# A change to a kernel

A Trainium2 kernel in raw Bass. Each change is traced through the code before it is run; then its result is given, and at the end why.

## The inputs

From the reference program:

~~~python
kernel_name = 'mk_gnn_ffn_d1_gnn_r8_d09e81'
~~~

The reference program's inputs, by name, type and shape:

~~~text
x: float32 [384, 1024]
src: int32 [6144]
dst: int32 [6144]
edge_type_5: int32 [6144]
L0_gnn_edge_type_weights: float32 [4]
L0_gnn_wq: float32 [1024, 1024]
L0_gnn_bq: float32 [1024]
L0_gnn_wk: float32 [1024, 1024]
L0_gnn_bk: float32 [1024]
L0_gnn_wv: float32 [1024, 1024]
L0_gnn_bv: float32 [1024]
L0_gnn_wiq: float32 [1024, 1024]
L0_gnn_biq: float32 [1024]
L0_gnn_wik: float32 [1024, 1024]
L0_gnn_bik: float32 [1024]
L0_gnn_wiv: float32 [1024, 1024]
L0_gnn_biv: float32 [1024]
L0_gnn_wo: float32 [1024, 1024]
L0_gnn_bo: float32 [1024]
L0_ffn_ln_g: float32 [1024]
L0_ffn_ln_b: float32 [1024]
L0_ffn_router_w: float32 [1024, 8]
L0_ffn_eg: float32 [8, 1024]
L0_ffn_eb: float32 [8, 1024]
L0_ffn_W1: float32 [8, 1024, 512]
L0_ffn_b1: float32 [8, 512]
L0_ffn_W2: float32 [8, 1024, 512]
L0_ffn_b2: float32 [8, 512]
L0_ffn_Wo: float32 [8, 512, 1024]
L0_ffn_bo: float32 [8, 1024]
~~~

## The kernel

This version passes the check below. Parts that the changes do not touch are left out, as marked.

~~~python
from contextlib import ExitStack, contextmanager
import numpy as np
import concourse.bass as bass
from concourse import mybir
from concourse.alu_op_type import AluOpType as ALU
F32 = mybir.dt.float32
F32R = mybir.dt.float32r
F16 = mybir.dt.float16
I32 = mybir.dt.int32
U32 = mybir.dt.uint32
ACT = mybir.ActivationFunctionType
AX = mybir.AxisListType.X
P = 128
N = 384
NT = N // P
D = 1024
KT = D // P
HEADS = 16
HD = D // HEADS
EDGES = 6144
EG = EDGES // P
NE = 8
# ... lines 23 to 28 left out
CW = 512
CE = CK * CW
GNN_CHUNKS = 7 * 4
EXP_CHUNKS = 6
CAP = P
# ... lines 34 to 36 left out
def expert_order():
    order = []
    for e in range(NE + 1):
        if e < NE:
            order += [(e, 0), (e, 1), (e, 2), (e, 3)]
        if e > 0:
# ... lines 43 to 49 stand in the diff
LNB_FREE = OUT_LAST + 8
XF_FREE = LNB_FREE + 1
UP_LAST = CHUNKS - 5
SLOT = [c % 3 for c in range(OUT_LAST)] + [4] + [(3, 0, 1, 2, 4)[j % 5] for j in range(len(EXPERT_ORDER))]
# ... lines 54 to 62 stand in the diff
    return max((p for p in range(c) if RAW[p] == RAW[c]), default=None)
def raw_loads(c):
    return sum(1 for p in range(c + 1) if RAW[p] == RAW[c])
def gnn_ffn(nc, x, src, dst, ety, srcb, dstb, ew, wg, bcols, bo, lng, lnb, lnbc_in, rw, egc, ebc, wf, b1, b2, be, out):
    ctx = ExitStack()
    with ctx:
        def sem(name):
            return ctx.enter_context(nc.semaphore(name))
        def psum(name, shape, dt=F32):
            return ctx.enter_context(nc.psum_tensor(name, shape, dt))
        def sb(stack, name, shape, dt):
            return stack.enter_context(nc.sbuf_tensor(name, shape, dt))
        raw = sb(ctx, "raw", [P, 3, CE], F32)
        hi = [sb(ctx, f"hi{s}", [P, CE], F32R) for s in range(3)]
        lo = [sb(ctx, f"lo{s}", [P, CE], F32R) for s in range(3)]
# ... lines 78 to 80 left out
        gnn = ExitStack()
        with gnn:
# ... lines 83 to 86 left out
            v_hi = sb(gnn, "v_hi", [P, NT, D], F32R)
            v_lo = sb(gnn, "v_lo", [P, NT, D], F32R)
            mask8 = sb(gnn, "mask8", [P, NT, N], F32)
            with ExitStack() as early:
                xin = sb(early, "xin", [P, NT, D], F32)
                src_i = sb(early, "src_i", [P, 2, PIECE * P], I32)
                dst_i = sb(early, "dst_i", [P, 2, PIECE * P], I32)
                keyb = sb(early, "keyb", [P, PIECE * P], F32)
                eqt = sb(early, "eqt", [P, 2, WIN * P], F32)
# ... lines 96 to 108 left out
        with ExitStack() as ffn:
            xres = sb(ffn, "xres", [P, NT, D], F32)
            raw5 = sb(ffn, "raw5", [P, CE], F32)
            lngb, lnbb = raw5[:, 0:D], raw5[:, D:2 * D]
            x2sg = sb(ffn, "x2sg", [P, 2 * CW], F32)
            x2c, sg, bob = x2sg[:, 0:CW], x2sg[:, CW:2 * CW], x2sg[:, 0:D]
            with ExitStack() as last:
                yg = sb(last, "yg", [P, 2 * NT, D], F32)
            xg = sb(ffn, "xg", [P, 2, D], F32)
            xg_hi = sb(ffn, "xg_hi", [P, 2, KT, P], F32R)
            xg_lo = sb(ffn, "xg_lo", [P, 2, KT, P], F32R)
            hi.append(sb(ffn, "hi3", [P, CE], F32R))
            lo.append(sb(ffn, "lo3", [P, CE], F32R))
# ... lines 122 to 131 stand in the diff
            xf, u = xfb[:, 0:NT, :], xfb[:, NT, :]
            brow = sb(ffn, "brow", [48, 2 * D], F32R)
            with ExitStack() as router:
                xft = sb(router, "xft", [P, KT, P], F32)
            raws += [raw5[:, :], xfb[:, NT - 1:NT + 1, :].rearrange("p a d -> p (a d)")]
            hh = sb(ffn, "hh", [P, CW], F32)
            with ExitStack() as router2:
# ... lines 139 to 141 left out
            rws = sb(ffn, "rws", [P, KT, NE], F32)
# ... lines 143 to 146 left out
            r3 = sb(ffn, "r3", [P, 10, NT], F32)
# ... lines 148 to 153 left out
            most = sb(ffn, "most", [P, 1], I32)
            over_cols = sb(ffn, "over_cols", [P, 2, KT], F32)
            lnbc, bw = over_cols[:, 0, :], over_cols[:, 1, :]
            rows_u = sb(ffn, "rows_u", [P, 2, NT], U32)
# ... lines 158 to 160 left out
        zbuf = nc.dram_tensor("z_rows", (N, D), F32, kind="Internal").ap()
        ybuf = nc.dram_tensor("y_rows", (LAST[0] * CAP, D), F32, kind="Internal").ap()
        mbuf = nc.dram_tensor("mask_rows", (N * N + WIN * P, 1), F32, kind="Internal").ap()
        mask_rows = mbuf[0:N * N, :].rearrange("(t p j) o -> p t (j o)", t=NT, p=P)
        ps = psum("ps", [P, 8, CW])
# ... lines 166 to 172 stand in the diff
        stats_ready, rstd_ready, pool_chain = sem("stats_ready"), sem("rstd_ready"), sem("pool_chain")
        normed, x_turned, x_hi, x_lo = sem("normed"), sem("x_turned"), sem("x_hi"), sem("x_lo")
        dve_chain, act_chain = sem("dve_chain"), sem("act_chain")
        bank_hi, group_evacuated = sem("bank_hi"), sem("group_evacuated")
        types_ready, base_filled, base_ready, base_stored = sem("types_ready"), sem("base_filled"), sem("base_ready"), sem("base_stored")
        places_ready, scattered, mask_in = sem("places_ready"), sem("scattered"), sem("mask_in")
        score_ready, score_max, exp_done, normalised = (
            sem("score_ready"), sem("score_max"), sem("exp_done"), sem("normalised"))
        first_inverse, first_normalised = sem("first_inverse"), sem("first_normalised")
        p_turned, at_hi_done, at_lo_done = sem("p_turned"), sem("at_hi_done"), sem("at_lo_done")
        o_ready, o_hi_done, o_lo_done = sem("o_ready"), sem("o_hi_done"), sem("o_lo_done")
        proj_ready, resid_in = sem("proj_ready"), sem("resid_in")
        stored = sem("stored")
        ffn_in, rows_in, ffn_consts, rows_ready = sem("ffn_in"), sem("rows_in"), sem("ffn_consts"), sem("rows_ready")
        resid_ready, var_ready, fr_ready, z_ready = sem("resid_ready"), sem("var_ready"), sem("fr_ready"), sem("z_ready")
        xf_turned, xft_ready, logits_ready, z_stored = sem("xf_turned"), sem("xft_ready"), sem("logits_ready"), sem("z_stored")
        gap_ready, gates_ready, sel_ready, pos_ready = sem("gap_ready"), sem("gates_ready"), sem("sel_ready"), sem("pos_ready")
        slot_oh_ready, tok_summed, tok_ready, rows_u_ready = sem("slot_oh_ready"), sem("tok_summed"), sem("tok_ready"), sem("rows_u_ready")
# ... lines 191 to 198 stand in the diff
        slot_gates, y_half, y_hi_done, y_lo_done = sem("slot_gates"), sem("y_half"), sem("y_hi_done"), sem("y_lo_done")
        rows_scaled, tile_added, last_summed, out_ready = sem("rows_scaled"), sem("tile_added"), sem("last_summed"), sem("out_ready")
# ... lines 201 to 207 stand in the diff
        def f0(e):
            return GNN_CHUNKS + 6 * e - 2
        def up_chunks(e):
            return f0(e) + (2 if e == 0 else 0)
# ... lines 212 to 223 left out
        last_rows = raws[RAW[UP_LAST]][:, 0:2 * NT * P].rearrange("p (e t s) -> p e t s", e=2, t=NT)
        last_slots = hi[SLOT[UP_LAST]][:, D:D + 2 * NT * P].rearrange("p (e t s) -> p e t s", e=2, t=NT)
        y_hi = [hi[SLOT[c]][:, 0:D] for c in (UP_LAST, UP_LAST + 1)]
        y_lo = [lo[SLOT[c]][:, 0:D] for c in (UP_LAST, UP_LAST + 1)]
        slot_gate = r3[:, 7, 0:2]
        lg, eq, ranked, oh1, gates, oh2, pos, tmp, posm, over_gate = (r8[:, j, :, :] for j in range(10))
# ... lines 230 to 235 left out
        def x_bank(t, half):
            return B[4 * half + t]
# ... lines 238 to 244 stand in the diff
            tokens = engine.value_load(most[0:1, 0:1])
            with engine.If(tokens > CAP):
                with engine.Fori(0, NE) as e:
                    yield e
                if at_end is not None:
                    engine.wait_ge(*at_end)
        block = ctx.enter_context(nc.Block())
        @block.sync
        def _(sp):
            xv = x.rearrange("(t p) d -> p t d", p=P)
            for t in range(NT):
                sp.dma_start(xin[:, t, :], xv[:, t, :]).then_inc(x_in[t], 16)
            def load(c):
                if raw_before(c) is not None:
                    wait_lo(sp, raw_before(c))
                srcw = wg[c] if c < GNN_CHUNKS else wf[EXPERT_ORDER[c - GNN_CHUNKS][0], EXPERT_ORDER[c - GNN_CHUNKS][1]]
                sp.dma_start(raws[RAW[c]], srcw).then_inc(raw_ready[RAW[c]], 16)
            for c in range(GNN_CHUNKS + 2):
                load(c)
                if c == 3:
                    sp.wait_ge(base_ready, 1)
                    sp.dma_start(mask_rows, mask8[:, :, :]).then_inc(base_stored, 16)
            sp.wait_ge(score_ready, NT * HEADS)
            for t in range(NT):
                sp.dma_start(xres[:, t, :], xv[:, t, :]).then_inc(resid_in, 16)
            for a, b in ((bob, bo), (lngb, lng), (lnbb, lnb)):
                sp.dma_start(a, b.partition_broadcast(P)).then_inc(resid_in, 16)
            for a, b in ((rws[:, :, :], rw), (lnbc, lnbc_in), (egb[:, 0, :, :], egc), (egb[:, 1, :, :], ebc)):
                sp.dma_start(a, b).then_inc(ffn_in, 16)
            sp.wait_ge(rows_in, 1)
# ... lines 275 to 286 stand in the diff
            stores = 0
            for c in range(LNB_FREE, CHUNKS):
                if stores < LAST[0] and c == min(f0(stores + 2) + 8, CHUNKS - 1):
                    y_store(stores, stores % 2)
                    stores += 1
                if c == XF_FREE:
                    sp.wait_ge(sel_set, 1)
                load(c)
            with crowded(sp, at_end=(over_added, NE * (NT - 1))) as e:
                sp.wait_ge(over_expert, e + 1)
                sp.wait_ge(over_sel, e + 1)
                for j in range(EXP_CHUNKS):
                    if j >= 3:
                        sp.wait_ge(over_w_lo, e * EXP_CHUNKS + (j - 2))
                    sp.dma_start(raws[j % 3], wf[bass.ds(e, 1), j].rearrange("o p c -> (o p) c")).then_inc(over_raw[j % 3], 16)
                for j, a in enumerate((egc, ebc)):
                    sp.dma_start(over_cols[:, j, :], a[:, bass.ds(e, 1), :].rearrange("p o k -> p (o k)")).then_inc(over_cols_in, 16)
                for t in range(1, NT):
                    if t > 1:
                        sp.wait_ge(over_turned, e * (NT - 1) + (t - 1))
                    sp.dma_start(xg[:, 1, :], zbuf[t * P:(t + 1) * P, :]).then_inc(over_z_in, 16)
            for n in range(2 * NT):
                rows, cut = slice(n % NT * P, (n % NT + 1) * P), slice(n // NT * CW, (n // NT + 1) * CW)
                sp.wait_ge(out_ready, n + 1)
                sp.dma_start(out[rows, cut], xres[:, n % NT, cut]).then_inc(stored, 16)
            sp.wait_ge(stored, 16 * 2 * NT)
        @block.gpsimd
        def _(pool):
            chain = [0]
            def link(ins):
                chain[0] += 1
                ins.then_inc(pool_chain, 1)
                pool.wait_ge(pool_chain, chain[0])
# ... lines 320 to 359 left out
            pool.iota(r8[:, 11, :, :], pattern=[[0, NT], [CAP, NE]], base=0, channel_multiplier=0,
                      allow_small_or_imprecise_dtypes=True).then_inc(ffn_consts, 1)
            for h in range(HEADS):
                pool.wait_ge(first_inverse, h + 1)
                pool.tensor_scalar(pr[:, h % 2, 0, :], pr[:, h % 2, 0, :], rinv[:, h % 2, 0:1], None,
                                   ALU.mult).then_inc(first_normalised, 1)
            def add_bias(t):
                pool.tensor_tensor(xres[:, t, :], xres[:, t, :], bob, ALU.add).then_inc(resid_ready, 1)
# ... lines 368 to 370 left out
            pool.memset(brow_f[:, :], 0.0).then_inc(rows_in, 1)
            for t in range(1, NT):
                add_bias(t)
            for t in range(NT):
                pool.wait_ge(var_ready, 2 * t + 1)
                pool.tensor_tensor(fr[:, t, 4:5], fr[:, t, 0:1], halfneg, ALU.pow).then_inc(fr_ready, 1)
# ... lines 377 to 385 stand in the diff
                                        in_offset=bass.IndirectOffsetOnAxis(ap=rows_u[:, j, t:t + 1], axis=0)).then_inc(y_rows_in[j][t], 16)
            def gather_tokens(e, par):
                pool.indirect_dma_start(out=xg[:, par, :], out_offset=None, in_=zbuf[:, :],
                                        in_offset=bass.IndirectOffsetOnAxis(ap=slot_tok[:, e:e + 1], axis=0)).then_inc(gathered[par], 16)
# ... lines 390 to 400 left out
            for e in range(NE):
# ... lines 402 to 404 left out
                if e == NE - 1:
                    pool.wait_ge(rows_u_ready, 1)
                    pool.wait_ge(y_stored[0], 16 * 3)
# ... lines 408 to 416 stand in the diff
                        gather_rows(n)
                    for n in (4, 5):
                        t, j = GATHERS[n]
                        pool.wait_ge(rows_scaled, n - 3)
                        ins = pool.tensor_tensor(xres[:, t, :], xres[:, t, :], yg[:, YG_SLOT[n], :], ALU.add)
# ... lines 422 to 424 left out
                if 1 <= e < NE - 2:
                    pool.wait_ge(chunk_used, f0(e) + 5)
                    select(e + 2, (e + 2) % 3)
        @block.scalar
        def _(act):
            for j, a in enumerate((src, dst, ety)):
# ... lines 431 to 438 left out
            def split_hi(c):
                act.wait_ge(raw_ready[RAW[c]], 16 * raw_loads(c))
                if before(c):
                    act.wait_ge(chunk_used, before(c))
                act.activation(hi[SLOT[c]][:, :], raws[RAW[c]], ACT.Copy).then_inc(hi_done, 1)
            chain = [0]
            def link(ins):
                chain[0] += 1
                ins.then_inc(act_chain, 1)
                act.wait_ge(act_chain, chain[0])
# ... lines 449 to 484 left out
            for h in range(HEADS + 2):
                if h >= 2:
                    o, rows = h - 2, slice(HD * (h % 2), HD * (h % 2) + HD)
# ... lines 488 to 499 left out
            split_hi(GNN_CHUNKS)
# ... lines 501 to 511 left out
            act.activation(r3[:, 8, :], r3[:, 7, :], ACT.Sigmoid)
            act.activation(r3[:, 9, :], r3[:, 7, :], ACT.Sigmoid, scale=-1.0).then_inc(gates_ready, 1)
            def scale_tokens(e, par):
                for a in range(2):
                    if e == 0 and a == 1:
                        act.wait_ge(dve_scaled, 1)
                        act.sem_inc(xg_scaled, 1)
                        act.activation(xg_hi[:, par, 4:8, :].rearrange("p k n -> p (k n)"), xg[:, par, CW:D], ACT.Copy).then_inc(xg_hi_done, 1)
# ... lines 520 to 522 left out
                        ins = act.activation(xg[:, par, k * P:(k + 1) * P], B[5 + a][:, (k % 4) * P:(k % 4 + 1) * P],
                                             ACT.Identity, scale=egb[:, 0, e, k:k + 1], bias=egb[:, 1, e, k:k + 1])
                    ins.then_inc(xg_scaled, 1)
# ... lines 526 to 534 stand in the diff
            scale_tokens(0, 0)
            for e in range(NE):
                nxt = [k if FIRST <= k < CHUNKS else None for k in range(f0(e) + 3, f0(e) + 9)]
                if e:
                    turned_hi(e - 1, (e - 1) % 2)
# ... lines 540 to 546 stand in the diff
                    if k:
                        split_hi(k)
            turned_hi(NE - 1, (NE - 1) % 2)
# ... lines 550 to 556 left out
            act.wait_ge(most_ready, 1)
            for n in (4, 5):
                t, j = GATHERS[n]
                act.wait_ge(y_rows_in[j][t], 16)
                act.activation(yg[:, YG_SLOT[n], :], yg[:, YG_SLOT[n], :], ACT.Copy, scale=r3[:, 8 + j, t:t + 1]).then_inc(rows_scaled, 1)
# ... lines 562 to 566 left out
            with crowded(act) as e:
                act.wait_ge(over_expert, e + 1)
                for j in range(EXP_CHUNKS):
                    act.wait_ge(over_raw[j % 3], e * 32 + 16 * (j // 3 + 1))
                    act.activation(hi[j][:, :], raws[j % 3], ACT.Copy).then_inc(over_w_hi, 1)
                act.wait_ge(over_cols_in, e * 32 + 32)
                for t in range(1, NT):
                    step = e * (NT - 1) + t
                    act.wait_ge(over_turned, step)
                    for k in range(KT):
                        ins = act.activation(xg[:, 0, k * P:(k + 1) * P], B[5 + k // 4][:, (k % 4) * P:(k % 4 + 1) * P],
                                             ACT.Identity, scale=over_cols[:, 0, k:k + 1], bias=over_cols[:, 1, k:k + 1])
                    ins.then_inc(over_scaled, 1)
# ... lines 580 to 586 stand in the diff
        def _(dve):
            chain = [0]
            def link(ins):
                chain[0] += 1
                ins.then_inc(dve_chain, 1)
                dve.wait_ge(dve_chain, chain[0])
            def split_lo(c):
                dve.wait_ge(hi_done, c + 1)
                dve.tensor_tensor(lo[SLOT[c]][:, :], raws[RAW[c]], f32(hi[SLOT[c]][:, :]), ALU.subtract).then_inc(lo_done, 1)
# ... lines 596 to 600 left out
            def x_norm(t):
                dve.wait_ge(rstd_ready, t + 1)
                dve.tensor_scalar(xin[:, t, :], xin[:, t, :], mv[:, t, 0:1], rs[:, 3 + t:4 + t], ALU.subtract, ALU.mult).then_inc(normed, 1)
            def x_rest(n):
                half, t = X_HALVES[n]
                dve.wait_ge(x_hi, n + 1)
                cut = (slice(None), slice(CK * half, CK * (half + 1)), slice(t * P, (t + 1) * P))
                dve.tensor_tensor(xt_lo[cut], x_bank(t, half).rearrange("p (k n) -> p k n", k=CK),
                                  f32(xt_hi[cut]), ALU.subtract).then_inc(x_lo, 1)
# ... lines 610 to 615 left out
            split_lo(0)
            for n in range(2 * NT):
                x_rest(n)
            split_lo(1)
            def evac(i):
                m, h = HALVES[i]
                group = i
                n0 = sum(NT if NAMES[HALVES[j][0]] == "v2" else 4 for j in range(i))
                if NAMES[m] == "v2":
                    for t in range(NT):
                        dve.wait_ge(bank_hi, n0 + t + 1)
                        cut = (slice(None), t, slice(h * CW, (h + 1) * CW))
                        ins = dve.tensor_tensor(v_lo[cut], banks(group)[t][:, :], f32(v_hi[cut]), ALU.subtract)
# ... lines 629 to 661 left out
            def duplicates(q):
# ... lines 663 to 677 left out
                dve.tensor_tensor(bits[:, 1, part], colf[:, 2, part], colf[:, 3, part], ALU.add).then_inc(places_ready, 1)
# ... lines 679 to 687 left out
            def maxima(h):
                if h >= 2:
                    dve.wait_ge(p_turned, NT * (h - 1))
                for i in range(NT):
                    dve.wait_ge(score_ready, NT * h + i + 1)
                    dve.tensor_tensor_reduce(out=pr[:, h % 2, i, :], in0=B[i][:, 0:N], in1=mask8[:, i, :],
                                             scale=-SCALE8, scalar=BIG, op0=ALU.add, op1=ALU.min,
                                             accum_out=negmax[:, h % 2, i:i + 1]).then_inc(score_max, 1)
            def normalise(h):
                dve.wait_ge(exp_done, NT * (h + 1))
                link(dve.reciprocal(rinv[:, h % 2, 1:NT], rsum[:, h % 2, 1:NT]))
                for i in range(1, NT):
                    dve.tensor_scalar(pr[:, h % 2, i, :], pr[:, h % 2, i, :], rinv[:, h % 2, i:i + 1], None,
                                      ALU.mult).then_inc(normalised, 1)
# ... lines 702 to 707 left out
            for h in range(HEADS + 2):
                if h + 1 < HEADS:
                    maxima(h + 1)
                if h >= 2:
                    o, rows = h - 2, slice(HD * (h % 2), HD * (h % 2) + HD)
                    dve.wait_ge(o_hi_done, o + 1)
                    dve.scalar_tensor_tensor(out=t_lo[rows, o // 2, :], in0=B[6 + h % 2][rows, 0:N],
                                             scalar=gbias[rows, 1, o // 2:o // 2 + 1], in1=f32(t_hi[rows, o // 2, :]),
                                             op0=ALU.add, op1=ALU.subtract).then_inc(o_lo_done, 1)
                if h == 3:
                    split_lo(OUT_LAST - 1)
                if h < HEADS:
                    for j in range(NT):
# ... lines 721 to 723 left out
                        dve.tensor_tensor(at_lo[:, h % 2, j, :], B[3 + j][:, 0:N], f32(at_hi[:, h % 2, j, :]),
                                          ALU.subtract).then_inc(at_lo_done, 1)
                if h + 1 < HEADS:
# ... lines 727 to 736 stand in the diff
                link(ins)
                link(dve.bn_aggr(to, stat.rearrange("p a b -> p (a b)")))
            def centre(t, h):
                cut = slice(h * CW, (h + 1) * CW)
                dve.scalar_tensor_tensor(out=u[:, cut], in0=xres[:, t, cut], scalar=fmv[:, t, 0:1], in1=lngb[:, cut],
                                         op0=ALU.subtract, op1=ALU.mult).then_inc(u_ready, 1)
            def scale_logits(t):
                link(dve.scalar_tensor_tensor(out=lg[:, t, :], in0=LOGITS[t], scalar=fr[:, t, 4:5], in1=bw,
                                              op0=ALU.mult, op1=ALU.add))
            for t in range(NT):
                dve.wait_ge(resid_ready, t + 1)
                for h in range(2):
                    cut = slice(h * CW, (h + 1) * CW)
                    dve.wait_ge(proj_ready, 2 * t + h + 1)
                    link(dve.tensor_tensor(xres[:, t, cut], xres[:, t, cut], B[2 * t + h], ALU.add))
# ... lines 752 to 755 left out
                    dve.wait_ge(xf_turned, 2 * t)
                centre(t, 0)
# ... lines 758 to 763 stand in the diff
                                              op0=ALU.mult, op1=ALU.add))
# ... lines 765 to 776 stand in the diff
                return v.unsqueeze(2).to_broadcast([P, NT, NE])
            def largest(values, top, onehot):
                link(dve.tensor_reduce(top, values, AX, ALU.max))
                link(dve.tensor_tensor(eq, values, wide(top), ALU.is_equal))
                link(dve.tensor_tensor(ranked, eq, order, ALU.mult))
                link(dve.tensor_reduce(mx, ranked, AX, ALU.max))
                link(dve.tensor_tensor(onehot, ranked, wide(mx), ALU.is_equal))
            dve.wait_ge(ffn_consts, 6)
            dve.wait_ge(logits_ready, NT)
            scale_logits(NT - 1)
            largest(lg, m1, oh1)
            link(dve.scalar_tensor_tensor(out=gates, in0=oh1, scalar=NEG, in1=lg, op0=ALU.mult, op1=ALU.add))
            largest(gates, m2, oh2)
            dve.tensor_tensor(sel16[:, :, :], oh1, oh2, ALU.add).then_inc(sel_ready, 1)
            dve.tensor_tensor(r3[:, 7, :], m1, m2, ALU.subtract).then_inc(gap_ready, 1)
            dve.wait_ge(sel_ready, 1)
            link(dve.tensor_scalar(tmp, sel16[:, :, :], -1024.0, 1024.0, ALU.mult, ALU.add))
            dve.wait_ge(pos_ready, 1)
            link(dve.tensor_copy(pos, B[3][:, 0:NT * NE].rearrange("p (t e) -> p t e", t=NT)))
            link(dve.tensor_tensor(posm, pos, tmp, ALU.add))
            for e in range(NE):
                for t in range(NT):
                    ins = dve.tensor_scalar(slot_oh[:, e, t, :], slots16[:, :], posm[:, t, e:e + 1], None, ALU.is_equal)
                ins.then_inc(slot_oh_ready, 1)
# ... lines 801 to 828 stand in the diff
                    dve.wait_ge(xg_hi_done, 2 * e + a + 1)
                    dve.tensor_tensor(xg_lo[:, par, half, :].rearrange("p k n -> p (k n)"), xg[:, par, a * CW:(a + 1) * CW],
                                      f32(xg_hi[:, par, half, :]).rearrange("p k n -> p (k n)"), ALU.subtract).then_inc(xg_lo_done, 1)
            def hidden_lo(e, par):
                dve.wait_ge(ht_hi_done, e + 1)
                dve.tensor_tensor(ht_lo[:, par, :, :].rearrange("p k n -> p (k n)"), B[2],
                                  f32(ht_hi[:, par, :, :]).rearrange("p k n -> p (k n)"), ALU.subtract).then_inc(ht_lo_done, 1)
            def store_y(e, par):
                dve.wait_ge(chunk_used, f0(e + 1) + 6 if e < NE - 1 else CHUNKS)
# ... lines 838 to 842 left out
            for k in range(4, 8):
                ins = dve.tensor_scalar(xg[:, 0, k * P:(k + 1) * P], B[6][:, (k % 4) * P:(k % 4 + 1) * P],
                                        egb[:, 0, 0, k:k + 1], egb[:, 1, 0, k:k + 1], ALU.mult, ALU.add)
            ins.then_inc(dve_scaled, 1)
            tokens_lo(0, 0)
# ... lines 848 to 854 stand in the diff
                    store_y(e - 2, e % 2)
                if nxt[0]:
                    split_lo(nxt[0])
                if e == NE - 1:
                    wait_lo(dve, UP_LAST)
                    for j in range(2):
                        for t in range(NT):
                            ins = dve.tensor_scalar(last_rows[:, j, t, :], slots16[:, :], posm[:, t, LAST[j]:LAST[j] + 1], None, ALU.is_equal)
                    ins.then_inc(last_oh, 1)
                if nxt[1]:
                    split_lo(nxt[1])
                dve.wait_ge(chunk_used, up_chunks(e) + 2)
                if e:
                    dve.wait_ge(h_ready, e)
# ... lines 869 to 886 stand in the diff
                link(dve.scalar_tensor_tensor(out=xres[:, t, :], in0=yg[:, YG_SLOT[n], :], scalar=r3[:, 8 + j, t:t + 1],
                                              in1=xres[:, t, :], op0=ALU.mult, op1=ALU.add))
            def y_rest(e, cut):
                dve.scalar_tensor_tensor(out=y_lo[e][:, cut], in0=y[:, e, cut], scalar=slot_gate[:, e:e + 1], in1=f32(y_hi[e][:, cut]),
                                         op0=ALU.mult, op1=ALU.subtract).then_inc(y_lo_done, 1)
# ... lines 892 to 898 left out
            y_rest(0, slice(0, D))
            add_rows(3)
            dve.wait_ge(chunk_used, CHUNKS)
            halves = [slice(0, CW), slice(CW, D)]
# ... lines 903 to 907 left out
            for half in range(2):
                for t in range(NT):
# ... lines 910 to 912 left out
                    dve.tensor_tensor(xres[:, t, halves[half]], xres[:, t, halves[half]], B[SUM_BANKS[t][half]],
                                      ALU.add).then_inc(out_ready, 1)
            dve.wait_ge(out_ready, 2 * NT)
            with crowded(dve) as e:
                dve.tensor_copy(fr[:, :, 7:8], over_gate[:, :, bass.ds(e, 1)])
                dve.tensor_copy(selx[:, 0, :], sels[:, bass.ds(e, 1)].to_broadcast([48, P])).then_inc(over_sel, 1)
                dve.wait_ge(over_sel, e + 1)
                for j in range(EXP_CHUNKS):
                    dve.wait_ge(over_w_hi, e * EXP_CHUNKS + (j + 1))
                    dve.tensor_tensor(lo[j][:, :], raws[j % 3], f32(hi[j][:, :]), ALU.subtract).then_inc(over_w_lo, 1)
                for t in range(1, NT):
                    step = e * (NT - 1) + t
                    dve.wait_ge(over_hi, step)
                    dve.tensor_tensor(xg_lo[:, 0, :, :].rearrange("p k n -> p (k n)"), xg[:, 0, :],
# ... lines 927 to 937 stand in the diff
                                      f32(ht_hi[:, 0, :, :]).rearrange("p k n -> p (k n)"), ALU.subtract).then_inc(over_h_lo, 1)
# ... lines 939 to 945 stand in the diff
        @block.tensor
        def _(pe):
            def three(o, a, b, first, last):
                for n, (s, m) in enumerate(((0, 0), (0, 1), (1, 0))):
# ... lines 950 to 964 left out
            def weight(c, k, cut=slice(0, CW)):
                w = slice(k * CW + cut.start, k * CW + cut.stop)
                return hi[SLOT[c]][:, w], lo[SLOT[c]][:, w]
            def half(i):
# ... lines 969 to 972 left out
                for part in range(2):
# ... lines 974 to 980 left out
                    for kk in range(CK):
                        k = CK * part + kk
                        if NAMES[m] == "v2":
                            for t in range(NT):
                                tok = slice(t * P, (t + 1) * P)
                                ins = three(banks(group)[t][:, :], (act_hi[:, k, tok], act_lo[:, k, tok]), weight(c, kk),
                                            k == 0, k == KT - 1)
                        else:
                            for b in range(4):
                                ins = three(banks(group)[b][:, 0:N], weight(c, kk, slice(b * P, (b + 1) * P)),
                                            (act_hi[:, k, :], act_lo[:, k, :]), k == 0, k == KT - 1)
                    ins.then_inc(chunk_used, 1)
            def scores(h):
                rows = slice(HD * (h % 2), HD * (h % 2) + HD)
                for i in range(NT):
                    if h > 0:
                        pe.wait_ge(score_max, 3 * (h - 1) + i + 1)
                    tok = slice(i * P, (i + 1) * P)
# ... lines 999 to 1009 left out
            def attend(h):
                if h >= 2:
                    pe.wait_ge(o_lo_done, h - 1)
                pair = slice((h // 2) * P, (h // 2 + 1) * P)
# ... lines 1014 to 1025 left out
            for h in range(HEADS + 1):
                if h < HEADS:
                    turn(h)
                if h >= 1:
                    attend(h - 1)
                if h + 2 < HEADS:
                    scores(h + 2)
            def router(t):
                for k in range(KT):
                    if k % 4 == 0:
                        pe.wait_ge(u_ready, 2 * t + k // 4 + 1)
                        if t:
                            pe.wait_ge(xft_ready, 2 * (t - 1) + k // 4 + 1)
                    ins = pe.transpose(B[6 + k // 4][:, (k % 4) * P:(k % 4 + 1) * P], u[:, k * P:(k + 1) * P], ident[:, :])
# ... lines 1040 to 1047 left out
            for t in range(NT):
                tok = slice(t * P, (t + 1) * P)
                for h in range(2):
                    for k in range(KT):
# ... lines 1052 to 1055 left out
                        elif k == 2 and h == 1:
                            router(t - 1)
                        ins = three(B[2 * t + h], (t_hi[:, k, tok], t_lo[:, k, tok]), weight(24 + 2 * h + k // CK, k % CK),
                                    k == 0, k == KT - 1)
                        if t == NT - 1 and (h, k) in ((0, CK), (1, 0), (1, CK - 1)):
                            ins.then_inc(chunk_used, 1)
                    ins.then_inc(proj_ready, 1)
            pe.wait_ge(ffn_in, 16 * 10)
            for k in range(KT):
                ins = pe.matmul(B[2][:, NE:2 * NE], lnbc[:, k:k + 1].to_broadcast([P, P]), rws[:, k, :], start=k == 0, stop=k == KT - 1)
            ins.then_inc(bw_ready, 1)
            keep_busy(4)
            router(NT - 1)
            keep_busy(12)
# ... lines 1070 to 1086 left out
            def turn_tokens(e, par):
                pe.wait_ge(gathered[par], 16 * (e // 2 + 1))
# ... lines 1089 to 1094 left out
            def up(bank, e, par, c, cols):
                pe.matmul(bank, selx[0:40, e % 3, :], brow[0:40, cols], start=True, stop=False)
# ... lines 1097 to 1103 left out
            def down(e, par, c):
                pe.wait_ge(ht_lo_done, e + 1)
                if e:
                    pe.wait_ge(y_ready, e)
                for part in range(2):
                    cols = slice(D + part * CW, D + (part + 1) * CW)
# ... lines 1110 to 1115 left out
            def turn_hidden(e):
                pe.wait_ge(h_ready, e + 1)
                if e:
                    pe.wait_ge(ht_lo_done, e)
                for k in range(HT):
                    ins = pe.transpose(B[2][:, k * P:(k + 1) * P], hh[:, k * P:(k + 1) * P], ident[:, :])
                ins.then_inc(h_turned, 1)
            turn_tokens(0, 0)
            pe.wait_ge(rows_ready, 1)
            for e in range(NE):
# ... lines 1126 to 1128 left out
                if e:
                    pe.wait_ge(x2_clipped, e)
# ... lines 1131 to 1133 left out
                if e:
                    pe.wait_ge(h_ready, e)
# ... lines 1136 to 1172 left out
            with crowded(pe) as e:
                pe.wait_ge(over_sel, e + 1)
                pe.wait_ge(over_w_lo, e * EXP_CHUNKS + EXP_CHUNKS)
                for t in range(1, NT):
                    step = e * (NT - 1) + t
# ... lines 1178 to 1183 left out
                    pe.wait_ge(over_lo, step)
                    over_sum(B[1], xg_hi, xg_lo, KT, 0, slice(CW, 2 * CW))
                    over_sum(B[0], xg_hi, xg_lo, KT, 2, slice(0, CW)).then_inc(over_up, 1)
                    pe.wait_ge(over_h, step)
# ... lines 1188 to 1190 left out
                    pe.wait_ge(over_h_lo, step)
                    over_sum(B[3], ht_hi, ht_lo, HT, 4, slice(D, D + CW))
                    over_sum(B[4], ht_hi, ht_lo, HT, 5, slice(D + CW, 2 * D)).then_inc(over_down, 1)
# ... lines 1194 to 1228 left out
~~~

## The check

Each version is built for the chip and then run in the instruction-level simulator with its race detector on. The run must end, and the outputs must be finite and agree with the reference within bounds. A version can fail by a data race, a semaphore race, a deadlock, NaN or inf, wrong values, a read of memory that it has not written, or a refusal by the build. The simulator fills memory that was never written with NaN and refuses most reads of bytes that still belong to an earlier tile.

## Change 1, to the kernel above

~~~diff
--- before.py
+++ after.py
@@ -43,7 +43,6 @@
             order += [(e - 1, 4), (e - 1, 5)]
     return order
 EXPERT_ORDER = expert_order()
-LO_ON_POOL = (1, 4)
 CHUNKS = GNN_CHUNKS + len(EXPERT_ORDER)
 RAWS = 7
 OUT_LAST = GNN_CHUNKS - 1
@@ -54,9 +53,6 @@
 RAW = [c % 3 if c < OUT_LAST else (c - OUT_LAST) % 5 if c < LNB_FREE else (5, 6, 3, 4, 0, 1, 2)[(c - LNB_FREE) % RAWS] for c in range(CHUNKS)]
 FIRST = GNN_CHUNKS + 5
 LAST = (NE - 2, NE - 1)
-POOL_LO = {c for c in range(FIRST, CHUNKS - 3) if (c - FIRST) % 6 in LO_ON_POOL} | {CHUNKS - 2}
-def nth(c):
-    return sum(1 for k in range(c + 1) if (k in POOL_LO) == (c in POOL_LO))
 def before(c):
     return max((p + 1 for p in range(c) if SLOT[p] == SLOT[c]), default=0)
 def raw_before(c):
@@ -122,10 +118,9 @@
             with ExitStack() as over:
                 over_wo_hi, over_wo_lo = sb(over, "over_wo_hi", [P, CE], F32R), sb(over, "over_wo_lo", [P, CE], F32R)
             raws = [raw[:, j, :] for j in range(3)] + [sb(ffn, f"raw{s}", [P, CE], F32)[:, :] for s in (3, 4)]
+            brow_f = raws[4][0:48, :]
             hi += [sb(ffn, "hi4", [P, CE], F32R), over_wo_hi]
             lo += [sb(ffn, "lo4", [P, CE], F32R), over_wo_lo]
-            with ExitStack() as rowbuild:
-                brow_f = sb(rowbuild, "brow_f", [48, 2 * D], F32)
             with ExitStack() as experts:
                 y = sb(experts, "y", [P, 2, D], F32)
             xfb = sb(ffn, "xfb", [P, NT + 1, D], F32)
@@ -166,7 +161,6 @@
         B = [ps[:, i, :] for i in range(8)]
         raw_ready = [sem(f"raw_ready{s}") for s in range(RAWS)]
         hi_done, lo_done, chunk_used = sem("hi_done"), sem("lo_done"), sem("chunk_used")
-        pool_lo_done = sem("pool_lo_done")
         x_in = [sem(f"x_in{t}") for t in range(NT)]
         edges_in, bias_in, keys_in = sem("edges_in"), sem("bias_in"), [sem("keys_in0"), sem("keys_in1")]
         consts_ready = sem("consts_ready")
@@ -191,8 +185,8 @@
         u_ready, bw_ready, dve_scaled = sem("u_ready"), sem("bw_ready"), sem("dve_scaled")
         gathered, sel_set = [sem("gathered0"), sem("gathered1")], sem("sel_set")
         xg_turned, xg_scaled, xg_hi_done, xg_lo_done = sem("xg_turned"), sem("xg_scaled"), sem("xg_hi_done"), sem("xg_lo_done")
-        x2_clipped, sig_done, h_ready, h_turned, ht_hi_done, ht_lo_done = (
-            sem("x2_clipped"), sem("sig_done"), sem("h_ready"), sem("h_turned"), sem("ht_hi_done"), sem("ht_lo_done"))
+        x2_clipped, silu_done, h_ready, h_turned, ht_hi_done, ht_lo_done = (
+            sem("x2_clipped"), sem("silu_done"), sem("h_ready"), sem("h_turned"), sem("ht_hi_done"), sem("ht_lo_done"))
         y_ready, y_stored = sem("y_ready"), [sem("y_stored0"), sem("y_stored1")]
         y_rows_in = [[sem(f"y_rows_in{j}_{t}") for t in range(NT)] for j in range(2)]
         last_oh, last_oh_turned, last_oh_ready = sem("last_oh"), sem("last_oh_turned"), sem("last_oh_ready")
@@ -201,7 +195,7 @@
         most_ready, over_raw, over_cols_in = sem("most_ready"), [sem(f"over_raw{s}") for s in range(3)], sem("over_cols_in")
         over_w_hi, over_w_lo, over_expert, over_z_in = sem("over_w_hi"), sem("over_w_lo"), sem("over_expert"), sem("over_z_in")
         over_sel, over_turned, over_hi, over_lo = sem("over_sel"), sem("over_turned"), sem("over_hi"), sem("over_lo")
-        over_up, over_clipped, over_sig, over_h = sem("over_up"), sem("over_clipped"), sem("over_sig"), sem("over_h")
+        over_up, over_clipped, over_silu, over_h = sem("over_up"), sem("over_clipped"), sem("over_silu"), sem("over_h")
         over_scaled, over_h_turned, over_h_hi, over_h_lo, over_down, over_added = (
             sem("over_scaled"), sem("over_h_turned"), sem("over_h_hi"), sem("over_h_lo"), sem("over_down"), sem("over_added"))
         over_dve = sem("over_dve")
@@ -238,7 +232,7 @@
         def f32(ap):
             return ap.bitcast(F32)
         def wait_lo(engine, c):
-            engine.wait_ge(pool_lo_done if c in POOL_LO else lo_done, nth(c))
+            engine.wait_ge(lo_done, c + 1)
         @contextmanager
         def crowded(engine, at_end=None):
             engine.wait_ge(most_ready, 1)
@@ -275,12 +269,16 @@
             for r in (0, 32):
                 for a, cut in ((b1, slice(0, CW)), (b2, slice(CW, 2 * CW)), (be, slice(D, 2 * D))):
                     sp.dma_start(brow_f[r:r + NE, cut], a).then_inc(ffn_in, 16)
-            for c in (GNN_CHUNKS + 2, GNN_CHUNKS + 3):
+            for c in (GNN_CHUNKS + 2, GNN_CHUNKS + 4, GNN_CHUNKS + 5):
                 load(c)
+            sp.wait_ge(rows_ready, 1)
+            load(GNN_CHUNKS + 3)
             for t in range(NT):
                 sp.wait_ge(z_ready, t + 1)
                 sp.dma_start(zbuf[t * P:(t + 1) * P, :], xf[:, t, :]).then_inc(z_stored, 16)
-                load(GNN_CHUNKS + 4 + t)
+                if t == 1:
+                    load(GNN_CHUNKS + 6)
+            sp.wait_ge(gathered[0], 16)
             def y_store(e, par):
                 sp.wait_ge(y_ready, e + 1)
                 sp.dma_start(ybuf[e * CAP:(e + 1) * CAP, :], y[:, par, :]).then_inc(y_stored[par], 16)
@@ -377,9 +375,6 @@
                 pool.wait_ge(var_ready, 2 * t + 2)
                 link(pool.tensor_tensor(fr[:, t, 6:7], fr[:, t, 1:2], halfneg, ALU.pow))
                 pool.tensor_tensor(fr[:, t, 5:6], fr[:, t, 3:4], fr[:, t, 6:7], ALU.mult).then_inc(fr_ready, 1)
-            def split_lo(c):
-                pool.wait_ge(hi_done, c + 1)
-                pool.tensor_tensor(lo[SLOT[c]][:, :], raws[RAW[c]], f32(hi[SLOT[c]][:, :]), ALU.subtract).then_inc(pool_lo_done, 1)
             def gather_rows(n):
                 t, j = GATHERS[n]
                 pool.indirect_dma_start(out=yg[:, YG_SLOT[n], :], out_offset=None, in_=ybuf[:, :],
@@ -408,9 +403,6 @@
                     pool.wait_ge(y_stored[1], 16 * 3)
                     for n in range(3):
                         gather_rows(n)
-                for c in range(f0(e) + 3, min(f0(e) + 9, CHUNKS)):
-                    if c in POOL_LO:
-                        split_lo(c)
                 if e == NE - 1:
                     pool.wait_ge(chunk_used, up_chunks(e) + 4)
                     for n in range(3, 6):
@@ -526,9 +518,9 @@
                     act.wait_ge(xg_scaled, 2 * e + a + 1)
                     act.activation(xg_hi[:, par, 4 * a:4 * a + 4, :].rearrange("p k n -> p (k n)"), xg[:, par, a * CW:(a + 1) * CW],
                                    ACT.Copy).then_inc(xg_hi_done, 1)
-            def sigmoid(e):
+            def silu(e):
                 act.wait_ge(x2_clipped, e + 1)
-                act.activation(sg[:, :], x2c[:, :], ACT.Sigmoid).then_inc(sig_done, 1)
+                act.activation(sg[:, :], x2c[:, :], ACT.Silu).then_inc(silu_done, 1)
             def turned_hi(e, par):
                 act.wait_ge(h_turned, e + 1)
                 act.activation(ht_hi[:, par, :, :].rearrange("p k n -> p (k n)"), B[2], ACT.Copy).then_inc(ht_hi_done, 1)
@@ -540,7 +532,7 @@
                 for k in nxt[0:3]:
                     if k:
                         split_hi(k)
-                sigmoid(e)
+                silu(e)
                 if e + 1 < NE:
                     scale_tokens(e + 1, (e + 1) % 2)
                 for k in nxt[3:6]:
@@ -580,7 +572,7 @@
                     act.wait_ge(over_scaled, step)
                     act.activation(xg_hi[:, 0, :, :].rearrange("p k n -> p (k n)"), xg[:, 0, :], ACT.Copy).then_inc(over_hi, 1)
                     act.wait_ge(over_clipped, step)
-                    act.activation(sg[:, :], x2c[:, :], ACT.Sigmoid).then_inc(over_sig, 1)
+                    act.activation(sg[:, :], x2c[:, :], ACT.Silu).then_inc(over_silu, 1)
                     act.wait_ge(over_h_turned, step)
                     act.activation(ht_hi[:, 0, :, :].rearrange("p k n -> p (k n)"), B[2], ACT.Copy).then_inc(over_h_hi, 1)
         @block.vector
@@ -727,10 +719,6 @@
                     normalise(h + 1)
             split_lo(OUT_LAST)
             split_lo(GNN_CHUNKS)
-            dve.wait_ge(ffn_in, 16 * 10)
-            link(dve.tensor_copy(brow[:, :], brow_f[:, :]))
-            dve.tensor_tensor(brow[32:48, :], brow_f[32:48, :], f32(brow[32:48, :]), ALU.subtract).then_inc(rows_ready, 1)
-            dve.wait_ge(rows_ready, 1)
             def both_stats(src, stat, to):
                 for h in range(2):
                     ins = dve.bn_stats(stat[:, h, :], src[:, h * CW:(h + 1) * CW])
@@ -758,6 +746,11 @@
                 link(dve.tensor_scalar(a, v, EPS, EPS, ALU.add, ALU.mult))
                 dve.tensor_tensor(b, a, v, ALU.add).then_inc(var_ready, 1)
                 centre(t, 1)
+                if t == NT - 1:
+                    dve.wait_ge(bw_ready, 1)
+                    link(dve.tensor_copy(bw, B[2][:, NE:2 * NE]))
+                    for r in range(NT - 1):
+                        scale_logits(r)
                 dve.wait_ge(u_ready, 2 * t + 2)
                 dve.wait_ge(fr_ready, 2 * t + 1)
                 link(dve.scalar_tensor_tensor(out=xf[:, t, :], in0=u[:, :], scalar=fr[:, t, 4:5], in1=lnbb[:, :],
@@ -765,12 +758,12 @@
                 both_stats(xf[:, t, :], xstat[:, t, :, :], fmv[:, t, 2:4])
                 link(dve.tensor_scalar(fr[:, t, 3:4], fmv[:, t, 2:3], -1.0, None, ALU.mult))
                 dve.tensor_scalar(fr[:, t, 1:2], fmv[:, t, 3:4], EPS, None, ALU.add).then_inc(var_ready, 1)
-                if t < NT - 1:
-                    split_lo(GNN_CHUNKS + 1 + t)
-            dve.wait_ge(bw_ready, 1)
-            link(dve.tensor_copy(bw, B[2][:, NE:2 * NE]))
-            for t in range(NT - 1):
-                scale_logits(t)
+                if t == 0:
+                    dve.wait_ge(ffn_in, 16 * 10)
+                    link(dve.tensor_copy(brow[:, :], brow_f[:, :]))
+                    dve.tensor_tensor(brow[32:48, :], brow_f[32:48, :], f32(brow[32:48, :]), ALU.subtract).then_inc(rows_ready, 1)
+                elif t == 1:
+                    split_lo(GNN_CHUNKS + 1)
             order, first_row = r8[:, 10, :, :], r8[:, 11, :, :]
             m1, m2, mx = r3[:, 0, :], r3[:, 1, :], r3[:, 2, :]
             def wide(v):
@@ -801,28 +794,30 @@
                 if e < 2:
                     dve.wait_ge(tok_summed, e + 1)
                     dve.tensor_copy(slot_tok[:, e:e + 1], TOK_BANK[e][:, e:e + 1]).then_inc(tok_ready, 1)
-            early = (slice(None), slice(None), slice(0, LAST[0]))
-            for j, oh in enumerate((oh1, oh2)):
-                link(dve.tensor_tensor(tmp[early], oh[early], pos[early], ALU.mult))
-                link(dve.tensor_reduce(r3[:, 5, :], tmp[early], AX, ALU.add))
-                link(dve.tensor_tensor(tmp[early], oh[early], first_row[early], ALU.mult))
-                link(dve.tensor_reduce(r3[:, 6, :], tmp[early], AX, ALU.add))
-                link(dve.scalar_tensor_tensor(out=r3[:, 3 + j, :], in0=r3[:, 5, :], scalar=float(CAP - 1),
-                                              in1=r3[:, 6, :], op0=ALU.min, op1=ALU.add))
-            dve.tensor_copy(rows_u[:, :, :], r3[:, 3:5, :]).then_inc(rows_u_ready, 1)
-            dve.wait_ge(gates_ready, 1)
-            link(dve.tensor_tensor(over_gate, oh1, wide(r3[:, 8, :]), ALU.mult))
-            link(dve.tensor_tensor(tmp, oh2, wide(r3[:, 9, :]), ALU.mult))
-            link(dve.tensor_tensor(tmp, tmp, over_gate, ALU.add))
-            link(dve.scalar_tensor_tensor(out=over_gate, in0=pos, scalar=float(CAP), in1=tmp, op0=ALU.is_ge, op1=ALU.mult))
-            link(dve.scalar_tensor_tensor(out=gates, in0=pos, scalar=float(CAP), in1=tmp, op0=ALU.is_lt, op1=ALU.mult))
-            for j, oh in enumerate((oh1, oh2)):
-                link(dve.tensor_tensor(tmp[early], oh[early], gates[early], ALU.mult))
-                link(dve.tensor_reduce(r3[:, 8 + j, :], tmp[early], AX, ALU.add))
-            link(dve.tensor_reduce(r3[:, 2, 0:1], B[3][:, NT * NE:(NT + 1) * NE], AX, ALU.max))
-            dve.tensor_copy(most[:, :], r3[:, 2, 0:1]).then_inc(most_ready, 1)
+            dve.tensor_reduce(r3[:, 2, 0:1], B[3][:, NT * NE:(NT + 1) * NE], AX, ALU.max)
             dve.wait_ge(tok_summed, NE)
             dve.tensor_copy(slot_tok[:, 2:NE], B[7][:, 2:NE]).then_inc(tok_ready, 1)
+            split_lo(FIRST - 3)
+            def gate_columns():
+                early = (slice(None), slice(None), slice(0, LAST[0]))
+                for j, oh in enumerate((oh1, oh2)):
+                    link(dve.tensor_tensor(tmp[early], oh[early], pos[early], ALU.mult))
+                    link(dve.tensor_reduce(r3[:, 5, :], tmp[early], AX, ALU.add))
+                    link(dve.tensor_tensor(tmp[early], oh[early], first_row[early], ALU.mult))
+                    link(dve.tensor_reduce(r3[:, 6, :], tmp[early], AX, ALU.add))
+                    link(dve.scalar_tensor_tensor(out=r3[:, 3 + j, :], in0=r3[:, 5, :], scalar=float(CAP - 1),
+                                                  in1=r3[:, 6, :], op0=ALU.min, op1=ALU.add))
+                dve.tensor_copy(rows_u[:, :, :], r3[:, 3:5, :]).then_inc(rows_u_ready, 1)
+                dve.wait_ge(gates_ready, 1)
+                link(dve.tensor_tensor(over_gate, oh1, wide(r3[:, 8, :]), ALU.mult))
+                link(dve.tensor_tensor(tmp, oh2, wide(r3[:, 9, :]), ALU.mult))
+                link(dve.tensor_tensor(tmp, tmp, over_gate, ALU.add))
+                link(dve.scalar_tensor_tensor(out=over_gate, in0=pos, scalar=float(CAP), in1=tmp, op0=ALU.is_ge, op1=ALU.mult))
+                link(dve.scalar_tensor_tensor(out=gates, in0=pos, scalar=float(CAP), in1=tmp, op0=ALU.is_lt, op1=ALU.mult))
+                for j, oh in enumerate((oh1, oh2)):
+                    link(dve.tensor_tensor(tmp[early], oh[early], gates[early], ALU.mult))
+                    link(dve.tensor_reduce(r3[:, 8 + j, :], tmp[early], AX, ALU.add))
+                dve.tensor_copy(most[:, :], r3[:, 2, 0:1]).then_inc(most_ready, 1)
             def tokens_lo(e, par):
                 for a in range(2):
                     half = slice(4 * a, 4 * a + 4)
@@ -848,7 +843,7 @@
             split_lo(FIRST - 2)
             split_lo(FIRST - 1)
             for e in range(NE):
-                nxt = [k if FIRST <= k < CHUNKS and k not in POOL_LO else None for k in range(f0(e) + 3, f0(e) + 9)]
+                nxt = [k if FIRST <= k < CHUNKS else None for k in range(f0(e) + 3, f0(e) + 9)]
                 if e:
                     hidden_lo(e - 1, (e - 1) % 2)
                 if e >= 2:
@@ -869,18 +864,21 @@
                 dve.tensor_scalar(x2c[:, :], B[1], 20.0, -20.0, ALU.min, ALU.max).then_inc(x2_clipped, 1)
                 if nxt[2]:
                     split_lo(nxt[2])
-                dve.wait_ge(sig_done, e + 1)
-                link(dve.tensor_tensor(sg[:, :], x2c[:, :], sg[:, :], ALU.mult))
                 if e + 1 < NE:
                     tokens_lo(e + 1, (e + 1) % 2)
+                if nxt[3]:
+                    split_lo(nxt[3])
+                dve.wait_ge(silu_done, e + 1)
                 dve.wait_ge(chunk_used, up_chunks(e) + 4)
                 if e:
                     dve.wait_ge(h_turned, e)
                 link(dve.tensor_tensor(hh[:, :], B[0], sg[:, :], ALU.mult))
                 dve.tensor_scalar(hh[:, :], hh[:, :], 10000.0, -10000.0, ALU.min, ALU.max).then_inc(h_ready, 1)
-                for k in nxt[3:6]:
+                for k in nxt[4:6]:
                     if k:
                         split_lo(k)
+                if e == 0:
+                    gate_columns()
             def add_rows(n):
                 t, j = GATHERS[n]
                 dve.wait_ge(y_rows_in[j][t], 16)
@@ -927,11 +925,9 @@
                                       f32(xg_hi[:, 0, :, :]).rearrange("p k n -> p (k n)"), ALU.subtract).then_inc(over_lo, 1)
                     dve.wait_ge(over_up, step)
                     dve.tensor_scalar(x2c[:, :], B[1], 20.0, -20.0, ALU.min, ALU.max).then_inc(over_clipped, 1)
-                    dve.wait_ge(over_sig, step)
-                    dve.tensor_tensor(sg[:, :], x2c[:, :], sg[:, :], ALU.mult).then_inc(over_dve, 1)
-                    dve.wait_ge(over_dve, e * (3 * (NT - 1)) + (3 * t - 2))
+                    dve.wait_ge(over_silu, step)
                     dve.tensor_tensor(hh[:, :], B[0], sg[:, :], ALU.mult).then_inc(over_dve, 1)
-                    dve.wait_ge(over_dve, e * (3 * (NT - 1)) + (3 * t - 1))
+                    dve.wait_ge(over_dve, e * (2 * (NT - 1)) + (2 * t - 1))
                     dve.tensor_scalar(hh[:, :], hh[:, :], 10000.0, -10000.0, ALU.min, ALU.max).then_inc(over_h, 1)
                     dve.wait_ge(over_h_hi, step)
                     dve.tensor_tensor(ht_lo[:, 0, :, :].rearrange("p k n -> p (k n)"), B[2],
@@ -939,7 +935,7 @@
                     dve.wait_ge(over_down, step)
                     dve.tensor_scalar(y[:, 0, :].rearrange("p (a n) -> p a n", a=2), ps[:, 3:5, :], 10000.0, -10000.0,
                                       ALU.min, ALU.max).then_inc(over_dve, 1)
-                    dve.wait_ge(over_dve, e * (3 * (NT - 1)) + 3 * t)
+                    dve.wait_ge(over_dve, e * (2 * (NT - 1)) + 2 * t)
                     dve.scalar_tensor_tensor(out=xres[:, t, :], in0=y[:, 0, :], scalar=fr[:, t, 7:8],
                                              in1=xres[:, t, :], op0=ALU.mult, op1=ALU.add).then_inc(over_added, 1)
                     dve.wait_ge(over_added, step)
~~~

### Trace

1. Hunks in order:
- `LO_ON_POOL`, `POOL_LO` and `nth` go; `wait_lo` becomes `lo_done >= c + 1`; `pool_lo_done` goes.
- `brow_f` moves from its own overlay to `raws[4][0:48, :]`.
- `sig_done`/`over_sig` become `silu_done`/`over_silu`.
- SP loads 30, 32, 33, waits `rows_ready`, loads 31; 34 loads at t==1; then it waits `gathered[0] >= 16`.
- Pool loses its splits.
- ACT computes Silu into `sg`.
- DVE builds `brow` at t==0, splits 29 at t==1 and 30 after `slot_tok`; the `bw` copy and `scale_logits(0..1)` move into t==2; `gate_columns` runs after expert 0; the DVE loop takes every split.
- The overflow `over_dve` count goes from 3 to 2 per tile.

2. Constants. `GNN_CHUNKS`=28, `CHUNKS`=76, `OUT_LAST`=27, `LNB_FREE`=35, `FIRST`=33, `f0(e)`=26+6e. RAW for 27..34 is 0,1,2,3,4,0,1,2; then 35→5, 36→6, 37→3, 38→4, 39→0. `brow_f` was 2·D=2048 fp32 wide, the width of a raw buffer when `CK`=4. Its overlay shared space with `y` and `xfb`, so no space is added.

3. Does `wait_lo` count correctly? `lo_done` must rise in chunk order. DVE order is 27, 28, 29 (t==1), 30 (`split_lo(FIRST - 3)`), 31, 32. At e=0 `nxt` is 29..34 with the first four None, leaving 33 and 34 through `nxt[4:6]`. e=1 gives 35..40, split at 0, 1, 2, 3, then 4:6. e=7 gives 71..75 and None. Every chunk appears once and in order, so value c+1 means chunk c.

4. Is `raws[4]` free when Pool memsets it? The old SP loaded 31 into that buffer after `rows_in`, with no `raw_before`. Its safety rested on the memset's completion and SP's own waits, chiefly `score_ready`, 48. Pool has passed `first_inverse` for all heads; the lines before the memset are left out. `add_bias(0)` must sit there, since the loop after starts at t=1, and `xres` arrives by DMAs that SP issues after that `score_ready` wait. The printed order supports the space being free, though the exact Pool wait is unseen.

5. Who overwrites `brow_f`? Memset, then `rows_in`, then six row DMAs. `ffn_in` totals (4+6)·16=160, and DVE waits 160 before reading. The copy is linked; the subtract increments `rows_ready`. SP waits it before load(31), so the write follows both reads. `brow` is separate storage, and PE waits `rows_ready`. The new `xf` write before the `brow` build cannot hit `brow_f`, because `raw4` and `xfb` are separate allocations. It also follows `proj_ready` and Pool's `fr_ready`, which come after attention.

6. Could SP block for ever? load(32) needs `lo_done>=28` and load(33) needs 29; both splits precede the DVE norm loop. `rows_ready` needs DVE t=0: `resid_ready`, `proj_ready`, `fr_ready` and `ffn_in`, none of which needs chunk 31. load(34) needs `lo_done>=30`, which is `split_lo(29)` at the end of t==1. Chunk 29 is already in raw 2, and its hi slot 0 needs chunk 24 used, value 25, which PE reaches at t=2 before router(1). No printed wait closes a ring.

7. `gathered[0] >= 16`. The z stores are already issued, and the token list comes from `tok_ready`, before DVE needs anything at 35 or above. The next gather on this semaphore belongs to expert 2, which reuses parity 0 of `xg` after expert 0 was read, hence after the full 16 arrived. It cannot supply part of the first 16. load(35) into `lngb/lnbb` is now later than before.

8. `bw` at t==2. PE issues it after all projections, including router(1), which waits `u_ready` of t=1 and so follows DVE's read of B[2] for t=1. It does not need `centre(2, …)`, so DVE's wait inside t==2 is met. `scale_logits(0)` and `(1)` read `fr[...,4]`, whose `fr_ready` values 1 and 3 were already waited. Could the earlier reads lose an order against PE? The steps they used to follow wait only on Pool, ACT and DVE semaphores; `bw_ready` remains their PE order. The `LOGITS` banks are left out, but the reads come sooner relative to router(2)'s logits.

9. `gate_columns`. The unlinked reduce writes `r3[:, 2, 0:1]`; its last reader in `largest` was linked. It reads B[3] after `pos_ready` and two `tok_summed` waits, the same PE waits as before. `most` copies it after many linked operations; the Trainium skill's scalar-operand page describes the DVE queue as one in-order queue, and its Vector page warns that adjacent dependent operations still need a wait. Here later operations' completion waits stand between. `gates_ready` comes from ACT before token scaling. `rows_u_ready` is consumed by Pool at e=7, and `most_ready` is printed only after the loops. PE's next write to B[3] in the down product waits `ht_lo_done`, after this function.

10. DVE loop, middle trip e=2: `f0`=38, `nxt`=41..46. `split_lo(44)` now precedes `h_ready`. ACT's split_hi(44) waits for chunk 39 used, value 40=f0+2, already reached for the x2 clip. load(44) needs `lo` of 37, done at e=1. ACT runs silu, scale_tokens(3), then split 44; DVE's `tokens_lo(3)` already depended on the middle part before `h_ready`. Last trip: chunk 74 needs value 70=f0(7)+2, and load(74) precedes `y_store(5)` at c=75. That store needs `store_y(5)`, at the start of DVE trip 7. No cycle.

11. Does the removed Pool wait on `hi_done` leave `yg` unguarded? The gathers still follow `y_stored` 48 on both parities, hence `store_y(5)`, and `chunk_used` for the last three. `last_rows` is written after DVE's own `split_lo(71)`. The overflow loads still follow `over_sel`, after every DVE split.

12. Silu. The Trainium skill's ScalarE page lists `Silu` among the functions, and SBUF fp32 operands are legal. x·sigmoid(x) equals the old two steps. `silu_done` orders the `sg` read. The next Silu waits for the next x2 clip, which is behind DVE's wait for `h_ready`, after the read. The clip overwrites `x2c` after the earlier `silu_done`. Simulator support for Silu is the small unknown.

13. Overflow counts: NT−1=2 tiles, two increments each. For e=0 the waits are 1, 2, 3, 4; for e=1 they start at 5 from a base of 4. `hh` multiply to clip and `y` clip to add are both covered.

14. Ranking: no certain fault appears. The riskiest new access is load(31) over `brow_f`, closed by `sp.wait_ge(rows_ready, 1)`. The memset into `raws[4]` with its hidden Pool wait, and hidden ACT ordering, leave the remaining doubt. The forecast is a pass.

Verdict before the run: it passes the check (chance of passing: 80 in 100).

### Result

The version failed with a data race.

~~~text
RaceCondition: Single-core race (core 0)
READ(rws) without proper synchronization with prior op WRITE(rws) that updates ffn_in to 16, but this READ only waited on ffn_in >= 0. The prior op is SDMA packets on HWDGE queue of SP (qSPDynamicHW) engines 0,1,2,3,4,5,6,7,8,9,10,11,12,13,14,15 (#40 on engine 0).
Prior Instruction I-121 :  SP DMACopy out=[dt.float32@rws_set:[[64, 128], [1, 64]]] in=[dt.float32@in_rw_set:[[64, 128], [1, 64]]] queue=qSPDynamicHW mode=Copy oob_is_err=True cce_op=AluOpType.bypass single_packet=False ant_dge_precooked=True  update:S[ffn_in]+=16
Current Instruction I-4735 :  PE Matmult wait:S[xft_ready]>=1 out=[dt.float32@ps_set:[[4096, 128], [1, 8]]] in=[dt.float32@rws_set:[[64, 128], [1, 8]], dt.float32@xft_set:[[1024, 128], [1, 128]]] start_tensor_calc=True stop_tensor_calc=False tile_size=(128, 128) tile_position=(0, 0) 
~~~

## Trying a fix

The message pairs SP's DMA into `rws`, which raises `ffn_in` to 16, with a PE matmul whose own wait is `xft_ready` >= 1; the reader has 0 of `ffn_in` behind it. Before the change, DVE waited for `ffn_in` 160 ahead of `for t in range(NT)`, so `u_ready` carried that order through `router(0)` to the matmul. The change moved the wait to the end of t == 0, after both `centre` calls; PE's own printed wait stands after the projections, too late for tile 0. A repair that waits on `ffn_in` as it stands must put all (4 + 6) * 16 = 160 before the first `rws` read. A smaller count could mix the ten DMAs. Waiting in `router` serves the reader and leaves the moved `brow` build in place. `lnbc` already has PE's later wait; `egb` is likely covered through `xg_turned`.

~~~diff
--- before.py
+++ after.py
@@ -1028,4 +1028,5 @@
                     scores(h + 2)
             def router(t):
+                pe.wait_ge(ffn_in, 16 * 10)
                 for k in range(KT):
                     if k % 4 == 0:
~~~

`router(0)` makes the transposes on which `xft_ready` depends, so its new wait precedes the reported matmul. The ten DMAs need `score_ready` and `rows_in`, which on the printed lines need no router output, so no ring is seen. PE adds no increment and no space. The remaining risk is a second fault hidden behind this stop, chiefly left-out ACT order, Silu support or the unlinked `r3` reduction. Chance of passing: 77 in 100.

The patched version passed the check.

The pass confirms that the full count of 160 on PE orders the `rws` read, and that no second fault hid behind the first in this check; the patched version was not run on a chip. It cures the fault. It gives up a possible overlap: `router(0)`'s transposes, which do not read `rws`, now wait as well. By the printed order, moving DVE's `ffn_in` wait back ahead of the norm loop would also serve; that was not run. The lines of `router` that issue the reported matmul and those that raise `xft_ready` are left out, so their place after the new wait is inferred from the message, from the operands and from the pass.

## Why change 1 failed

The deciding rule is in the Trainium skill's DMA page: data has landed only at the full semaphore increment, and in the failing version no order ran from that count to the matmul. SP issues the `rws` load after the DMAs that raise `resid_in`, so a wait on `resid_in` proves nothing about `rws`. Before the change, DVE's full wait ahead of the norm loop protected the read. A chip could thus multiply by stale `rws`.

The trace in hindsight. Step 5 went wrong by leaving a part out. It counted `ffn_in` to 160 and tested only the `brow_f` reads, with "DVE waits 160 before reading". It treated the moved wait as if it served nothing else. The loop over `rws`, `lnbc` and the two halves of `egb` feeds the same semaphore, and no step asked who reads them.

The printed code shows the route: `centre` increments `u_ready`, `router` waits for it, and the call `router(t - 1)` stands inside the projections, ahead of PE's only printed `ffn_in` wait in the failing version.

Step 8 even placed router(1) before the `bw` matmuls, but followed PSUM banks and `fr`, not the SBUF operands of the matmuls that go with `router`. Step 6 asked only whether waits can block, not which orders they had supplied. Step 14's "no certain fault appears" fell with these. The doubts that the trace named, among them Silu, load(31), the memset's hidden Pool wait and the hidden ACT ordering, were not the fault, and the patched version passed with all of them in place.

To carry over. When a wait on a semaphore is moved later on one engine, list every buffer whose filling it counts and each reader, on that engine or on another. Then check which reads relied on the wait, directly or through increments that used to follow it, and have no other order after the full count.
